# A change to a kernel

A Trainium2 kernel in raw Bass. Each change is traced through the code before it is run; then its result is given, and at the end why.

## The inputs

From the reference program:

~~~python
kernel_name = 'mk_adaln_d1_jaxref_r4_8db7de'
~~~

The reference program's inputs, by name, type and shape:

~~~text
L0_attn_in_features: float32 [8, 512, 256]
L0_attn_q_proj_weight: float32 [256, 256]
L0_attn_k_proj_weight: float32 [256, 256]
L0_attn_v_proj_weight: float32 [256, 256]
L0_attn_o_proj_weight: float32 [256, 256]
L0_ffn_ln_g: float32 [256]
L0_ffn_ln_b: float32 [256]
L0_ffn_wq: float32 [256, 256]
L0_ffn_wk: float32 [256, 256]
L0_ffn_wv: float32 [256, 256]
L0_ffn_wo: float32 [256, 256]
L0_ffn_gate_w: float32 [8, 256]
L0_ffn_w1: float32 [8, 256, 1024]
L0_ffn_b1: float32 [8, 1024]
L0_ffn_w2: float32 [8, 1024, 256]
L0_ffn_b2: float32 [8, 256]
L0_c: float32 [8, 256]
L0_wmod: float32 [256, 1536]
~~~

## The kernel

This version passes the check below. Parts that the changes do not touch are left out, as marked.

~~~python
import itertools
from contextlib import ExitStack
import numpy as np
import concourse.bass as bass
from concourse import mybir
F32 = mybir.dt.float32
BF16 = mybir.dt.bfloat16
I32 = mybir.dt.int32
ALU = mybir.AluOpType
ACT = mybir.ActivationFunctionType
AX_X = mybir.AxisListType.X
P = 128
# ... lines 13 to 20 left out
HEADS = (16, 32)
# ... lines 22 to 29 left out
TILES = 2
TILE_ROWS = 64
PASSES = (2, 1)
MAX_ROW = 61
UNIT_HEADS = 8
GROUP = 4
BATCHES = 8
SUM_COLUMNS = 64
UNITS = ((0, 1), (2, 3, 4, 5))
# ... lines 39 to 44 left out
TURN_SLOT = 1
NEWTON_PIECE = 3 + GUESS_STEPS
LN_PIECES = NEWTON_PIECE + 3
def head_at(k):
    return k // 2 + k % 2 * (GROUP // 2)
# ... lines 50 to 56 stand in the diff
def column_of(a, g, i, k):
    per = GROUP // TILES
    return (g % (UNIT_HEADS // GROUP) * PASSES[a] + i) * per + head_at(k) % per
PIECES = {"ffn_sum": 2, "expert_in": 2, "expert_out": 4}
SLOTS = GROUP
def in_pieces(*item):
    return [(*item, part) for part in range(PIECES[item[0]])]
def one_each(steps):
    return [(step,) for step in steps]
def attention(main, lead, beside, handed=(), hand_on=None, rows_after=(ROWS_AFTER, ROWS_AFTER), sooner={}, with_values=False):
    out, waiting = [], {}
    for at, item in handed:
        waiting.setdefault(at, []).append(item)
    def later(at, item):
        at = sooner.get(item, at)
        if at is not None:
            waiting.setdefault(at, []).append(item)
# ... lines 74 to 76 left out
    for p in range(count):
        steps = lead[p] if p < len(lead) else ()
        for h, half in enumerate((range(2), range(2, SLOTS))):
            if p < len(main):
                for k in half:
                    out.append(("scores", *main[p], k))
            if len(steps) == 2:
                out += [("maxima", *steps[h], k) for k in range(GROUP)]
            elif steps:
                out += [("maxima", *steps[0], k) for k in half]
            ready = [item for k in half for item in waiting.pop((p, k), [])]
            out += sorted(ready, key=lambda item: item[0] != "values")
            for k in half:
                out += beside.pop(p * SLOTS + k, [])
# ... lines 91 to 100 left out
        for off, a, s in steps:
            if s % GROUP == GROUP - 1:
                at = (p + rows_after[a]) * SLOTS + TURN_SLOT
# ... lines 104 to 110 left out
    for slot in sorted(beside):
        assert slot >= count * SLOTS
        out += beside[slot]
    return out
def place(plan, at, items, every=1):
    for n, item in enumerate(items):
        plan.setdefault(at + n * every, []).append(item)
def place_at(plan, ats, items):
    for at, item in zip(ats, items, strict=True):
        plan.setdefault(at, []).extend(in_pieces(*item) if item[0] in PIECES else [item])
def steps_of_attention(off, a):
    return [(off, a, s) for s in range(T_STEPS * HEADS[a] // GROUP)]
def layernorm_items(off, n):
    return [("layernorm", off, n, piece) for piece in range(LN_PIECES)]
def place_norm(plan, ats, off, n):
    place_at(plan, ats, layernorm_items(off, n))
# ... lines 127 to 136 left out
def slot_of(first, n):
    return SLOTS * (first + n // 10) + n % 10
def cluster(b, j, under=()):
    items = [("gelu_table", b, j)]
    for n in range(4):
        items += [*in_pieces("expert_in", b, j, n), ("gelu", b, j, n)]
    return items + list(under)
def norm_under(b, n):
    return layernorm_items(b, n)[2:]
# ... lines 146 to 161 stand in the diff
    main = steps_of_attention(0, 1) + steps_of_attention(2, 0)
    for n in range(1, BATCHES - 2):
        one, two = steps_of_attention(n, 1), steps_of_attention(n + 2, 0)
        main += one[:2 * UNIT_STEPS] + two[:UNIT_STEPS] + one[2 * UNIT_STEPS:] + two[UNIT_STEPS:]
    return main + steps_of_attention(BATCHES - 2, 1) + steps_of_attention(BATCHES - 1, 1)
def main_order():
    return steps_of_attention(0, 0) + steps_of_attention(1, 0) + steps_of_run()
POSITION = {step: n for n, step in enumerate(main_order())}
EXPERT_BANKS = {}
def place_cluster(plan, first, n, b, j, under=()):
    slot = slot_of(first, n)
    place(plan, slot, cluster(b, j, under), 0)
    step = slot // SLOTS + 2 * T_STEPS * HEADS[0] // GROUP
    EXPERT_BANKS[b, j] = "scores%d" % ((GROUP * step + 3) % 3)
def place_expert_out(plan, first, numbers, b, j, k):
    for part, n in enumerate(numbers):
        place(plan, slot_of(first, n), [("expert_out", b, j, k, part)])
def place_units(plan, first, numbers, items):
    for n, item in zip(numbers, items, strict=True):
        place(plan, slot_of(first, n), [item])
def place_pass(plan, first, n):
# ... lines 183 to 185 left out
    place_units(plan, first, (23,), [("head_features", b, 0, 1)])
    place_units(plan, first, (33, 41, 43, 53), out_items(b))
    place_units(plan, first, (191, 231, 231, 243, 281), heads_items(n, 1, 0))
    place_units(plan, first, (271, 301, 301, 321, 351), heads_items(n + 2, 0, 0))
    place_units(plan, first, (421, 441, 441, 463, 491), heads_items(n, 1, 1))
    place_units(plan, first, (71, 73), in_pieces("ffn_sum", e, 0))
    place_units(plan, first, (81, 83), in_pieces("ffn_sum", e, 1))
# ... lines 193 to 253 left out
def place_tail(plan, first):
# ... lines 255 to 259 left out
    place_units(plan, first, (191, 231, 231, 242, 281), heads_items(n, 1, 0))
    place_units(plan, first, (341, 371, 371, 391, 411), heads_items(n, 1, 1))
    place_units(plan, first, (53, 61), in_pieces("ffn_sum", e, 0))
    place_units(plan, first, (63, 71), in_pieces("ffn_sum", e, 1))
# ... lines 264 to 270 left out
    place_units(plan, first, (93, 152, 153), [("load_expert_in", e, 1), ("store_y", e, 0), ("load_expert_out", e, 1)])
    place_units(plan, first, (151, 153), features_items(b, 2))
    place_units(plan, first, (11, 93, 211, 251, 333, 411),
                [("stacks", n, 4), ("stacks", n, 5), *(("stacks", n + 1, u) for u in UNITS[1])])
# ... lines 275 to 278 left out
    place_units(plan, first, (293,), [("load_expert_in", n, 0)])
# ... lines 280 to 282 left out
    place_units(plan, first, (342, 351, 352), [("store_y", n - 1, 1), ("load_gate", n + 1), ("load_expert_out", n, 0)])
    place_units(plan, first, (413, 421), in_pieces("ffn_sum", n, 0))
    place_units(plan, first, (423, 431), in_pieces("ffn_sum", n, 1))
    place_units(plan, first, (442, 433, 433), [("keep_x", n + 1), ("bias_columns", n), ("bias_part", n + 1, 0)])
    place_cluster(plan, first, 433, n, 0)
    place_units(plan, first, (451,), [("load_expert_in", n, 1)])
    place_expert_out(plan, first, (441, 443, 453, 463), n, 0, 0)
    place_expert_out(plan, first, (473, 483, 493, 503), n, 0, 1)
    place_units(plan, first, (512, 513), [("store_y", n, 0), ("load_expert_out", n, 1)])
    place_cluster(plan, first, 523, n, 1)
    place_units(plan, first, (551,), [("load_expert_in", n + 1, 0)])
# ... lines 294 to 299 stand in the diff
    norm = layernorm_items(0, 0)
    start = [("load_x", 0), *norm[:NEWTON_PIECE + 1]]
    norm_1, qk_0 = layernorm_items(1, 0), qk_items(0, 0)
    scale = [*norm[NEWTON_PIECE + 1:]]
    first = [("load_x", 1), *features_items(0, 0)]
    for n, item in enumerate(qk_0):
        first.append(item)
        first += norm_1[n - 3:n - 2] if 3 <= n < 7 else norm_1[4:NEWTON_PIECE + 1] if n == 7 else []
    second = [*v_items(0, 0), ("stacks", 0, 0)]
    before = []
    beside = {}
    place(beside, 4, [("stacks", 0, 1)])
    place(beside, 12, [("ffn_weights", 0)])
    place(beside, 1, norm_1[NEWTON_PIECE + 1:])
    place_at(beside, (5, 7), features_items(1, 0))
    place(beside, 8, [("load_residual", 0), ("load_mod", 0)])
    place_at(beside, (18, 22, 26), qk_items(0, 1)[:3])
# ... lines 317 to 321 left out
    place_at(beside, (1, 7, 9, 13, 17), qk_items(0, 1)[3:])
    place_at(beside, (23, 27, 31, 35), v_items(0, 1))
    place(beside, 22, [("stacks", 1, 0)])
    place(beside, 38, [("stacks", 1, 1)])
    place(beside, 67, [("first_v", 1)])
    place_at(beside, (72, 72), [("head_features", 0, 0, 0), ("head_features", 0, 0, 1)])
    norm_1, norm_2 = layernorm_items(0, 1), layernorm_items(0, 2)
    place_at(beside, (75, 75, 77), out_items(0)[:3])
    place(beside, 77, [norm_1[0], out_items(0)[3]], 0)
    place(beside, 79, norm_1[1:], 0)
    place(beside, 82, [("load_residual", 1), ("load_gate", 0)])
    place(beside, 80, norm_2[:NEWTON_PIECE + 1], 0)
    place(beside, 82, [("load_mod", 1)])
    half = 20
    left = []
    before += attention(main[:half], ahead[FIRST_LEAD:half + FIRST_LEAD + 1], beside, early, left, rows_after=(1, ROWS_AFTER),
                        sooner={("normalise", 0, 0, 3): (17, 3)})
    before += [item for kind in ("values", "sums_out", "max_rows", "store_max", "load_max", "normalise") for at, item in left if item[0] == kind]
    before += norm_2[NEWTON_PIECE + 1:] + features_items(0, 2) + qk_items(1, 0) + [("stacks", 0, 2)]
    beside = {}
    place_at(beside, (1, 3, 5, 7), v_items(1, 0))
    place_at(beside, (9, 11), features_items(0, 1))
    place(beside, 14, [("keep_v", 0), ("keep_x", 0)])
    place(beside, 13, [("stacks", 0, 3)])
    place_at(beside, (22, 30, 30, 37, 45), heads_items(1, 0, 0))
# ... lines 347 to 353 left out
    for n in range(1, BATCHES - 2):
        place_pass(beside, PASS * n, n)
    place_tail(beside, PASS * (BATCHES - 2))
    main = steps_of_run()
    run = attention(main, one_each(main[LEAD:]), beside, handed, with_values=True)
    return (("start", start), ("scale", scale), ("first", first), ("second", second), ("before", before), ("run", run))
# ... lines 360 to 365 stand in the diff
        return ["scores%d" % ((GROUP * POSITION[item[1:4]] + item[4]) % 3)]
    if kind == "values":
# ... lines 368 to 373 stand in the diff
        return [("side", EXPERT_BANKS[item[1:3]])[item[3]]] if item[3] < 2 else []
    return []
BANKS = ("scores0", "scores1", "scores2", "max0", "max1", "max2", "out", "side")
def number_fills(plan):
# ... lines 378 to 380 left out
    for name, items in plan:
        unfinished = set()
        assert len(set(items)) == len(items)
        for item in items:
            if item[0] in PIECES and item[-1]:
                fills[name, item] = fills[name, (*item[:-1], 0)]
                if item[-1] == PIECES[item[0]] - 1:
                    unfinished.remove(fills[name, item][0][0])
# ... lines 389 to 395 stand in the diff
                assert bank not in unfinished, (name, item)
                if item[0] in PIECES:
                    unfinished.add(bank)
                fills[name, item].append((bank, begun[bank]))
# ... lines 400 to 402 left out
def build(nc, x, wq1, wk1, wv1, wo1, ln_g, ln_b, wq2, wk2, wv2, wo2, w1, b1, w2, b2, c, wmod, out):
    _, S, D = x.shape
    E, _, F = w1.shape
    T = S // P
    C = D // P
    FT = F // P
    EXP_TOK = S // 2
# ... lines 410 to 415 stand in the diff
              nc.dram_tensor("k_parts1", (2, C, SLICES, P, S), BF16, kind="Internal").ap()]
    raw_dram = [nc.dram_tensor("out_raw%d" % a, (HEADS[a] // GROUP, P, S), F32, kind="Internal").ap() for a in range(2)]
    inverse_dram = [nc.dram_tensor("inverse%d" % a, (C, HEADS[a] // C, S), F32, kind="Internal").ap() for a in range(2)]
    max_dram = nc.dram_tensor("max_rows", (2, M_PARTS, BLOCK, P // BLOCK, BLOCK), BF16, kind="Internal").ap()
    mod_dram = nc.dram_tensor("mod_rows", (BATCHES, 4 * D), F32, kind="Internal").ap()
    with ExitStack() as ctx:
# ... lines 422 to 425 left out
        def sem(name):
            return ctx.enter_context(nc.semaphore(name))
        region = {b: psum("bank_" + b, [P, 512])[:, :] for b in BANKS}
# ... lines 429 to 431 left out
        q_stack = [sb("q_stack%d" % n, [P, UNIT_HEADS, S], BF16) for n in range(3)]
        k_stack = [sb("k_stack%d" % n, [P, UNIT_HEADS, S], BF16) for n in range(3)]
        probs = [sb("probs%d" % n, [P, GROUP, S]) for n in range(2)]
        v_tile = [sb("v_tile%d" % a, [P, T, HEADS[a], WIDTH[a] + 1]) for a in range(2)]
        w_qkv = [[sb("w%s%d" % (n, a), [P, C, D]) for n in "qkv"] for a in range(2)]
        w_o = [sb("wo%d" % a, [P, C, D]) for a in range(2)]
        w_in = sb("w_in", [P, C, F])
        w_out = sb("w_out", [P, FT, D])
        v_next = sb("v_next", [P, T, HEADS[1], WIDTH[1]])
# ... lines 441 to 443 left out
        x_res = [sb("x_res%d" % n, [P, T, D]) for n in range(2)]
# ... lines 445 to 460 left out
        hidden_T = sb("hidden_T", [P, FT, EXP_TOK])
        y_out = sb("y_out", [P, 2, 2, D])
        mod_bc = sb("mod_bc", [P, 3, D])
        gb_bc = [sb("gb_bc%d" % n, [P, D]) for n in range(2)]
        mod_T = sb("mod_T", [P, 2 * C, BATCHES])
        mod_cur = sb("mod_cur", [P, 2 * C])
        b1_T = sb("b1_T", [P, E * FT])
        b1_cur = sb("b1_cur", [P, 2, FT])
# ... lines 469 to 475 left out
        blank = x_res[1][:, :, :].rearrange("p t d -> p (t d)").bitcast(BF16).rearrange("p (i s) -> p i s", s=S)
        flat_x = expert_xT[:, :, :].rearrange("p c s -> p (c s)")
        c_T = flat_x[:, 0:C * BATCHES].rearrange("p (c b) -> p c b", c=C)
        silu = flat_x[:, C * BATCHES:4 * C * BATCHES].rearrange("p (n c b) -> p n c b", n=3, c=C)
# ... lines 480 to 485 stand in the diff
            return flat_tile.rearrange("p (c d) -> p c d", c=shape[0])
        stage_w = [stage(w_in, C * D * i, (C, D)) for i in range(4)]
        stage_w2 = [stage(w_out, C * D * i, (C, D)) for i in range(2)]
        stage_b1 = stage(w_out, 2 * C * D, (1, P))[:, 0, :]
# ... lines 490 to 492 left out
        drained = {b: sem("drained_" + b) for b in BANKS}
# ... lines 494 to 538 left out
        values_done = [sem("values_done%d" % a) for a in range(2)]
# ... lines 540 to 547 left out
        x1_made = sem("x1_made")
        ffn_scaled = sem("ffn_scaled")
        ffn_x_made = sem("ffn_x_made")
        bias_gated = sem("bias_gated")
# ... lines 552 to 557 stand in the diff
        y_stored = [sem("y_stored%d" % j) for j in range(2)]
        main_names = ("before", "run")
        def number(fill):
            return fill[1]
        def wait(eng, semaphore, value):
            if value > 0:
                eng.wait_ge(semaphore, value)
        def filled_by(name, item):
            return fills[name, item] if (name, item) in fills else fills[name, (*item, 0)]
        def walk(eng, share, names, in_pieces=False):
            for name, items in plan:
                if name not in names:
                    continue
                if not in_pieces:
                    items = [i[:-1] if i[0] in PIECES else i for i in items
                             if i[0] not in PIECES or i[-1] == PIECES[i[0]] - 1]
                for item in items:
                    if item[0] in share:
                        share[item[0]](item[1], filled_by(name, item), *item[2:])
        def previous_qk(a, b):
# ... lines 578 to 588 stand in the diff
        def rows_sent(b, a, g):
            return 16 * M_PARTS * (HEADS[a] // GROUP // 2 * b + g // 2 + 1)
        def rows_stored(b, a, g):
            return 16 * TILES * (HEADS[a] // GROUP // 2 * b + g // 2 + 1)
        def chunk_of(a, g):
            return g * GROUP * C // HEADS[a]
        scaled_order = []
        for b, a, g in group_order:
            if not turned_on_chip(b, a, g) and (b, a, chunk_of(a, g)) not in scaled_order:
                scaled_order.append((b, a, chunk_of(a, g)))
        scaled_number = {chunk: n for n, chunk in enumerate(scaled_order)}
        turned_groups = [[(b, g) for b, a2, g in group_order if a2 == a and turned_on_chip(b, a, g)] for a in range(2)]
        stored_groups = [[[(b, g) for b, a2, g in group_order if a2 == a and g % 2 == n and not turned_on_chip(b, a, g)]
# ... lines 602 to 611 left out
        def buffer_of(u, b):
            return (unit_number[b, u] + 1) % 3
        def buffer_free(u, b):
            at = unit_number[b, u] - 3
            if at < 0:
                return values_done[0], 0
            of, user = unit_order[at]
            a = 0 if user in UNITS[0] else 1
            return values_done[a], steps_of[a] * of + 2 * T * (UNITS[a].index(user) + 1)
        def unit_of(a, h):
            return UNITS[a][h // UNIT_HEADS]
        stack_dmas = [4 + 4, 4 + 4, 2 + 2, 2 + 2, 2 + 2, 2 + 2]
        copies = 2 * len(Q_COPIES)
        steps_of = [T * h // GROUP for h in HEADS]
        def load_stack(eng, b, u, dram, stack, rows):
            a = 0 if u in UNITS[0] else 1
            at = u % 2 * UNIT_HEADS
# ... lines 629 to 638 left out
        def load_first_stack(eng, dram, stack, rows):
# ... lines 640 to 642 left out
            for g in range(UNIT_HEADS // GROUP):
                for i in range(PASSES[0]):
                    at = column_of(0, g, i, 0)
# ... lines 646 to 649 left out
        def newton_step(eng, b, n, part):
            a, y, t = root[:, n, 0, :], rstd[:, n, :], root[:, n, 1, :]
            wait(eng, rstd_made[n], ROOT_STEPS * b + part)
# ... lines 653 to 668 left out
        def _(sp):
            for j in range(2):
                sp.sem_inc(y_stored[j], 1)
            sp.sem_inc(y_made, 1)
            side_fill = {}
            def head_features(b, f, a, cc):
# ... lines 675 to 677 left out
            def ffn_sum(b, f, mc):
                side_fill[1] = f[0]
            def side_read(what):
                if what in side_fill:
                    wait(sp, filled["side"], number(side_fill[what]) + 1)
# ... lines 683 to 695 left out
            def load_gate(b, f):
                wait(sp, y_made, 2 * b - 1)
                sp.dma_start(gb_bc[b % 2][:, :], mod_dram[b, 3 * D:4 * D].partition_broadcast(P)).then_inc(gate_loaded, 16)
                for j in range(2):
                    sp.dma_start(x_res[b % 2][:, 2 * j, :], b2[(b * 2 + j) % E].partition_broadcast(P)).then_inc(gate_loaded, 16)
            hidden_fill = {}
            def expert_in(b, f, j, n):
                hidden_fill[0] = f[0]
            def load_expert_in(b, f, j):
                e = (b * 2 + j) % E
# ... lines 706 to 708 left out
                if b or j:
                    bank, _ = hidden_fill[0]
                    wait(sp, filled[bank], number(hidden_fill[0]) + 1)
                sp.dma_start(w_in[:, :, :], w1[e].rearrange("(c p) n -> p c n", p=P)).then_inc(w_in_loaded, 16)
            def load_expert_out(b, f, j):
                e = (b * 2 + j) % E
# ... lines 715 to 717 left out
                wait(sp, y_made, 2 * b + j + 1)
                sp.dma_start(w_out[:, :, :], w2[e].rearrange("(f p) n -> p f n", p=P)).then_inc(w_out_loaded, 16)
            def qk(b, f, a, t, oc, half):
# ... lines 721 to 723 left out
                dram = (q_dram, k_dram)[t][a][b % 2]
                dst = dram[:, oc * P:(oc + 1) * P, :] if a == 0 else dram[oc]
                dst = dst.rearrange("i p s -> p i s")
# ... lines 727 to 732 stand in the diff
                    wait(sp, parts_stored[a][oc], 16 * copies * (b + 1))
                wait(sp, *buffer_free(u, b))
                if b == 0 and u == 0:
                    sp.wait_ge(blank_in[0], 16 * 2)
                elif b == 0 and u == 1:
                    wait(sp, ones_made, 2)
                elif b == 1 and u == 0:
                    sp.wait_ge(blank_in[1], 16 * 6)
                    sp.wait_ge(ones_made, 3)
                if b == 0 and u == 0:
                    load_first_stack(sp, q_dram, q_stack, TILE_ROWS)
                    return
                load_stack(sp, b, u, q_dram, q_stack, TILE_ROWS)
                if b or u not in (0, 2):
                    load_stack(sp, b, u, k_dram, k_stack, products)
            def sums_out(b, f, a, s):
# ... lines 749 to 755 left out
                wait(sp, drained["out"], group_number[b, a, g] + 1)
                sp.dma_start(raw_dram[a][g], out_raw[:, g % 2, :]).then_inc(raw_stored[a][g % 2], 16)
            def rows_of(a, cc):
                per = HEADS[a] // GROUP // C
                return raw_dram[a][per * cc:per * (cc + 1)].rearrange("g (k r) s -> (g k) r s", k=GROUP)
            def load_sums(b, f, a, cc):
                last = HEADS[a] // GROUP // C * (cc + 1) - 1
                for g in (last - 1, last):
# ... lines 764 to 766 left out
                columns = HEADS[a] // C * S // P
# ... lines 768 to 789 left out
            def load_max(b, f, a, g):
                u = unit_of(a, g * GROUP)
                per, at = GROUP // TILES, column_of(a, g, PASSES[a] - 1, 0)
                wait(sp, max_sent[a][g % 2], rows_sent(b, a, g))
                for t in range(TILES):
                    first = MAX_ROW + t * TILE_ROWS
                    dst = q_stack[buffer_of(u, b)][first:first + M_PARTS, at:at + per, :]
                    src = max_dram[g % 2][:, t * per * T:(t + 1) * per * T].rearrange("m (k c) q j -> m k (c q j)", k=per)
                    sp.dma_start(dst, src).then_inc(max_stored[a][g % 2], 16)
            def store_y(b, f, j):
                wait(sp, y_made, 2 * b + j + 2)
                half = out[b].rearrange("(j t p) d -> j p t d", j=2, p=P)[j]
                sp.dma_start(half, y_out[:, j, :, :]).then_inc(y_stored[j], 16)
            walk(sp, {"load_x": load_x}, ("start",))
            for i, w in enumerate((wq1, wk1)):
# ... lines 805 to 817 left out
            sp.wait_ge(mod_rows_made, 4)
            sp.dma_start(mod_dram[:, :], mod_row[:, :, :].rearrange("b v d -> b (v d)")).then_inc(mod_stored, 16)
            walk(sp, {"load_x": load_x, "load_residual": load_residual, "load_mod": load_mod, "load_gate": load_gate,
# ... lines 821 to 826 stand in the diff
        @block.gpsimd
        def _(pool):
            pool.memset(ident[:, :], 0.0).then_inc(const_made, 1)
# ... lines 830 to 839 left out
            def qk(b, f, a, t, oc, half):
# ... lines 841 to 844 left out
                wait(pool, drained[bank], number(f[0]) + 1)
# ... lines 846 to 852 left out
            def max_rows(b, f, a, g):
                groups = HEADS[a] // GROUP
# ... lines 855 to 869 left out
            def scores(b, f, a, s, k):
# ... lines 871 to 873 left out
                wait(pool, drained[bank], number(f[0]) + 1)
# ... lines 875 to 878 left out
            def ffn_input(b, f, half):
# ... lines 880 to 882 left out
                for t in range(2 * half, 2 * half + 2):
                    wait(pool, ffn_scaled, T * b + t + 1)
                    pool.tensor_tensor(ffn_x[:, t, :], ffn_x[:, t, :], mod_bc[:, 2, :], ALU.add).then_inc(ffn_x_made, 1)
            def attention_out(b, f, t):
                (bank, _), = f
                wait(pool, residual_loaded, 16 * (b + 1))
# ... lines 889 to 895 stand in the diff
                wait(pool, drained[bank], number(f[0]) + 1)
                pool.tensor_tensor(y_out[:, j, :, :], y_out[:, j, :, :], x_res[b % 2][:, 2 * j:2 * j + 2, :], ALU.add)\
                    .then_inc(y_made, 1)
            def bias_part(b, f, piece):
                wait(pool, gate_loaded, 48 * (b + 1))
                res = x_res[b % 2]
# ... lines 902 to 904 left out
                for t in (1, 3, 0, 2):
                    wait(pool, bias_gated, 2 * b + t // 2 + 1)
                    pool.tensor_tensor(res[:, t, :], x1[:, t, :], res[:, t // 2 * 2, :], ALU.add).then_inc(res_made, 1)
# ... lines 908 to 912 left out
            pool.memset(k_stack[0][:, :, :], -1.0).then_inc(ones_made, 1)
            walk(pool, {"layernorm": layernorm, "qk": qk, "max_rows": max_rows, "scores": scores, "ffn_input": ffn_input, "bias_part": bias_part,
                        "attention_out": attention_out, "expert_out": expert_out}, main_names)
        @block.scalar
        def _(act):
# ... lines 918 to 928 left out
            act.dma_start(stage_b1[0:E * FT, :], b1.rearrange("e (f p) -> (e f) p", p=P)).then_inc(b1_in, 16)
# ... lines 930 to 947 left out
            def qk(b, f, a, t, oc, half):
                (bank, n), = f
                wait(act, filled[bank], number(f[0]) + 1)
# ... lines 951 to 956 left out
            def v(b, f, a, t):
                (bank, n), = f
                wait(act, filled[bank], number(f[0]) + 1)
# ... lines 960 to 962 left out
                nc.scalar.activation(dst, region[bank][:, 0:D].rearrange("p (h d) -> p h d", d=d), ACT.Copy)\
                    .then_inc(drained[bank], 1)
            def to_features(b, f, n, cc):
# ... lines 966 to 968 left out
                wait(act, filled[bank], number(f[0]) + 1)
                if n == 1:
                    next_fill[0] = f[0]
                    nc.scalar.activation(ffn_xT_next[:, cc, :], region[bank], ACT.Copy).then_inc(drained[bank], 1)
                else:
                    if b == 0 and cc == 0:
                        act.wait_ge(affine_in, 32)
                    nc.scalar.activation(act_T[:, cc, :], region[bank], ACT.Identity, bias=lnb_T[:, cc:cc + 1],
                                         scale=lng_T[:, cc:cc + 1]).then_inc(drained[bank], 1)
            def scores(b, f, a, s, k):
                q0 = (s % T) * P if CAUSAL[a] else 0
                if k == 0:
                    if POSITION[b, a, s] >= 2:
                        of, other, was = order[POSITION[b, a, s] - 2]
                        wait(act, values_done[other], steps_of[other] * of + was + 1)
                bank, _ = f[0]
                wait(act, filled[bank], number(f[0]) + 1)
                nc.scalar.activation(probs[s % 2][:, head_at(k), q0:S], region[bank][:, q0:S], ACT.Exp,
                                     scale=float(WIDTH[a]) ** -0.5).then_inc(drained[bank], 1)
            def sums_out(b, f, a, s):
                g = s // T
                steps = T * HEADS[a] // GROUP
                wait(act, values_done[a], steps * b + s + 1)
# ... lines 992 to 998 left out
                nc.scalar.activation(out_raw[:, g % 2, :], outb[:, :], ACT.Copy).then_inc(drained["out"], 1)
            def head_features(b, f, a, cc):
                (bank, _), = f
                wait(act, filled[bank], number(f[0]) + 1)
                nc.scalar.activation(heads_T[a][:, cc, :], region[bank], ACT.Copy).then_inc(drained[bank], 1)
            hidden_fill = {}
            def expert_in(b, f, j, n):
# ... lines 1006 to 1009 left out
            def gelu(b, f, j, n):
                bank, _ = hidden_fill[n]
                wait(act, filled[bank], number(hidden_fill[n]) + 1)
                if n == 0:
                    wait(act, b1_made, 2 * (b + 1))
                    wait(act, y_made, 2 * b + j + 1)
# ... lines 1016 to 1018 left out
                ins.then_inc(drained[bank], 1)
            def bias_columns(b, f):
                for j in range(2):
                    e = (b * 2 + j) % E
                    nc.scalar.activation(b1_cur[:, j, :], b1_T[:, e * FT:(e + 1) * FT], ACT.Copy).then_inc(b1_made, 1)
            def first_v(b, f):
                wait(act, values_done[0], steps_of[0] * b)
                wait(act, drained["side"], number(last_v[0]) + 1)
                nc.scalar.activation(v_tile[0][:, :, :, 0:WIDTH[0]], next_values(0), ACT.Copy).then_inc(first_v_kept, 1)
            def keep_v(b, f):
                wait(act, values_done[1], steps_of[1] * b)
                nc.scalar.activation(v_tile[1][:, :, :, 0:WIDTH[1]], v_next[:, :, :, :], ACT.Copy).then_inc(v_kept, 1)
            def ffn_sum(b, f, mc):
                sum_fill[0] = f[0]
            sum_fill, next_fill = {}, {}
            def keep_x(b, f):
                if sum_fill:
                    bank, _ = sum_fill[0]
                    wait(act, drained[bank], number(sum_fill[0]) + 1)
                if next_fill:
                    bank, _ = next_fill[0]
                    wait(act, drained[bank], number(next_fill[0]) + 1)
# ... lines 1041 to 1046 left out
        def _(pe):
# ... lines 1048 to 1064 left out
            def start_fill(f):
                bank, _ = f
                wait(pe, drained[bank], number(f))
# ... lines 1068 to 1079 left out
            def wait_drained(fs, into=None):
                for bank, n in {bank: (bank, n) for bank, n in sorted(fs)}.values():
                    if bank != into:
                        wait(pe, drained[bank], number((bank, n)) + 1)
# ... lines 1084 to 1109 left out
            def maxima(b, f, a, s, k):
# ... lines 1111 to 1125 left out
                for i in range(PASSES[a]):
                    for kk, to in ((k - 1, pair_bank["max"]), (k, bank)):
                        rows, at = tile_rows(kk), column_of(a, g, i, kk)
                        last = i == PASSES[a] - 1
# ... lines 1130 to 1133 left out
            def scores(b, f, a, s, k):
# ... lines 1135 to 1146 left out
                for i in range(PASSES[a]):
                    for kk, to in ((k - 1, pair_bank["scores"]), (k, bank)):
                        rows, at = tile_rows(kk), column_of(a, g, i, kk)
                        last = i == PASSES[a] - 1
# ... lines 1151 to 1154 left out
            def values(b, f, a, s):
                g, kt = s // T, s % T
                q0 = kt * P if CAUSAL[a] else 0
                if kt == 0:
                    start_fill(f[0])
                    if a == 1 and s == 0:
                        wait(pe, v_kept, b + 1)
                    if a == 0 and b == 1 and s == 0:
                        pe.wait_ge(first_v_kept, 1)
                bank, _ = scores_fill[s % 2]
                wait(pe, drained[bank], number(scores_fill[s % 2]) + 1)
                if CAUSAL[a]:
                    wait(pe, masked_made, T * HEADS[a] // GROUP * b + s + 1)
                for k in range(GROUP):
                    ins = pe.matmul(outb[32 * k:32 * k + WIDTH[a] + 1, q0:S], v_tile[a][:, kt, g * GROUP + k, :],
                                    probs[s % 2][:, k, q0:S], start=(kt == 0), stop=(kt == T - 1),
                                    skip_group_check=True)
                ins.then_inc(values_done[a], 1)
            def normalise(b, f, a, g):
                wait(pe, drained["out"], group_number[b, a, g] + 1)
# ... lines 1175 to 1179 left out
            def head_features(b, f, a, cc):
# ... lines 1181 to 1183 left out
                wait(pe, drained[turned], number(turned_fill[a]) + 1)
# ... lines 1185 to 1187 left out
                heads_fill[cc] = f[0]
            heads_fill = {}
            turned_fill = {}
            def normalise_noted(b, f, a, g):
                normalise(b, f, a, g)
# ... lines 1193 to 1199 left out
                    ins = pe.matmul(region[bank][:, 0:D], heads_T[0][:, cc, t * P:(t + 1) * P], w_o[0][:, cc, :],
                                    start=(cc == 0), stop=(cc == C - 1))
                ins.then_inc(filled[bank], 1)
# ... lines 1203 to 1210 stand in the diff
                                start=(cc == 0), stop=(cc == C - 1))
# ... lines 1212 to 1230 stand in the diff
                    ins.then_inc(filled[bank], 1)
# ... lines 1232 to 1245 stand in the diff
            pe.wait_ge(weights_in, 32)
            turn_weight(2, outb)
            turn_weight(3, region["max2"])
            pe.wait_ge(b1_in, 16)
            pe.transpose(region["scores1"][:, 0:E * FT], stage_b1[0:E * FT, :], ident[0:E * FT, 0:E * FT]).then_inc(pro_filled, 1)
            pe.wait_ge(gates_in, 32)
            rows_at = ((region["max0"][0:BATCHES, 0:2 * D], 768, 1280),
                       (region["max1"][0:BATCHES, 0:D], 512, 768), (region["max1"][0:BATCHES, D:2 * D], 1280, 1536))
# ... lines 1254 to 1260 left out
            for k in range(4):
                pe.matmul(outb[:, k * P:(k + 1) * P], zeros, zeros, start=True, stop=True)
            walk(pe, {"v": v}, ("second",), in_pieces=True)
            pe.wait_ge(pro_drained, 9)
            pe.wait_ge(mod_rows_made, 4)
# ... lines 1266 to 1272 stand in the diff
            def first_guess(b, n, part):
                a, y, t = root[:, n, 0, :], rstd[:, n, :], root[:, n, 1, :]
                if part:
                    wait(dve, rstd_made[n], ROOT_STEPS * b + part)
                if part == 0:
                    ins = v.tensor_scalar(a, mean_var[:, n, :, 1], LN_EPS, None, ALU.add)
                elif part == 1:
                    ins = v.tensor_scalar(t.bitcast(I32), a.bitcast(I32), 1, None, ALU.logical_shift_right)
                else:
                    ins = v.tensor_scalar(y.bitcast(I32), t.bitcast(I32), -1.0, float(0x5F3759DF), ALU.mult, ALU.add)
                ins.then_inc(rstd_made[n], 1)
            def scale_and_modulate(half):
# ... lines 1285 to 1287 left out
                for t in range(2 * half, 2 * half + 2):
                    wait(dve, ffn_scaled, t + 1)
                    v.scalar_tensor_tensor(out=ffn_x[:, t, :], in0=ffn_x[:, t, :], scalar=rstd[:, 1, t:t + 1],
                                           in1=mod_bc[:, 2, :], op0=ALU.mult, op1=ALU.add).then_inc(ffn_x_made, 1)
            def layernorm(b, f, n, piece):
# ... lines 1293 to 1295 left out
                elif n == 1 and piece < 2:
                    wait(dve, x1_made, T * b + 2 * piece + 2)
                elif n == 2 and piece < 2:
# ... lines 1299 to 1302 left out
                elif piece == 2:
# ... lines 1304 to 1332 left out
            def to_features(b, f, n, cc):
# ... lines 1334 to 1339 left out
                wait(dve, filled[bank], number(f[0]) + 1)
                if cc == 0:
                    wait(dve, mod_cur_made, b + 1)
                v.tensor_scalar(act_T[:, cc, :], region[bank], mod_cur[:, C + cc:C + cc + 1], mod_cur[:, cc:cc + 1],
                                ALU.mult, ALU.add).then_inc(drained[bank], 1)
            def qk(b, f, a, t, oc, half):
# ... lines 1346 to 1354 left out
                v.tensor_tensor(rest[:, t, cols], region[bank][:, 0:S // 2], parts[t][:, 0, oc, cols], ALU.subtract)\
                    .then_inc(drained[bank], 1)
            last_column = {}
            def maxima(b, f, a, s, k):
                g, qt = s // T, s % T
                bank, _ = f[0]
                wait(dve, filled[bank], number(f[0]) + 1)
                at = head_at(k) * T + qt
                dst = max_column[:, g % 2, at:at + 1]
                last_column[a, g] = f[0]
                if CAUSAL[a]:
                    keys = (qt + 1) * P
                    v.tensor_tensor_reduce(region[bank][:, 0:keys], region[bank][:, 0:keys], causal[:, S - keys:S],
                                           1.0, -3e38, ALU.add, ALU.max, dst).then_inc(drained[bank], 1)
                else:
                    v.tensor_reduce(dst, region[bank], AX_X, ALU.max).then_inc(drained[bank], 1)
            def max_rows(b, f, a, g):
# ... lines 1372 to 1375 left out
                wait(dve, drained[bank], number(last_column[a, g]) + 1)
# ... lines 1377 to 1384 left out
            def normalise(b, f, a, g):
                d = WIDTH[a]
                bank, _ = f[0]
                wait(dve, filled[bank], number(f[0]) + 1)
# ... lines 1389 to 1392 left out
                if last_normalise:
                    was, _ = last_normalise[0]
                    wait(dve, drained[was], number(last_normalise[0]) + 1)
# ... lines 1396 to 1399 left out
                v.tensor_tensor(dst, turned[:, :, :, 0:d], inv.unsqueeze(3).broadcast_to([P, T, GROUP, d]), ALU.mult)\
                    .then_inc(drained[bank], 1)
            def invert(b, f, a, cc):
                n = scaled_number[b, a, cc]
                wait(dve, sums_loaded, 16 * (n + 1))
                columns = HEADS[a] // C * S // P
# ... lines 1406 to 1411 left out
            def attention_out(b, f, t):
                (bank, _), = f
                wait(dve, filled[bank], number(f[0]) + 1)
                if t == 0:
                    wait(dve, mod_loaded, 16 * (b + 1))
                    wait(dve, res_made, T * b)
                v.tensor_tensor(x1[:, t, :], region[bank][:, 0:D], mod_bc[:, 0, :], ALU.mult).then_inc(drained[bank], 1)
            def ffn_sum(b, f, mc):
                (bank, _), = f
                wait(dve, filled[bank], number(f[0]) + 1)
                wait(dve, x_kept, b + 1)
                v.tensor_tensor(expert_xT[:, mc, :], region[bank], ffn_xT[:, mc, :], ALU.add).then_inc(drained[bank], 1)
            def expert_out(b, f, j, k):
                (bank, _), = f
                wait(dve, filled[bank], number(f[0]) + 1)
# ... lines 1427 to 1432 stand in the diff
            dve.wait_ge(silu_exp, 1)
            v.tensor_scalar(silu[:, 1, :, :], silu[:, 0, :, :], 1.0, None, ALU.add).then_inc(silu_step, 1)
            dve.wait_ge(silu_step, 1)
# ... lines 1436 to 1439 left out
            for i, bank in enumerate((region["max0"], region["max1"])):
# ... lines 1441 to 1446 left out
            cols = region["scores1"][:, 0:2 * C * BATCHES].rearrange("p (k b) -> p k b", b=BATCHES)
            v.tensor_copy(mod_T[:, 0:C, :], cols[:, 0:C, :]).then_inc(mod_cols_made, 1)
            v.tensor_scalar(mod_T[:, C:2 * C, :], cols[:, C:2 * C, :], 1.0, None, ALU.add).then_inc(mod_cols_made, 1)
# ... lines 1450 to 1456 left out
            v.tensor_copy(b1_T[:, :], region["scores1"][:, 0:E * FT]).then_inc(pro_drained, 1)
            dve.wait_ge(pro_filled, 8)
            gates = ((0, region["max1"][0:BATCHES, 0:D]), (1, region["max1"][0:BATCHES, D:2 * D]))
# ... lines 1460 to 1468 left out
            for k, row in ((0, 0), (1, 3)):
                v.scalar_tensor_tensor(out=mod_row[:, row, :], in0=gate_tmp[:, k, 0, :], scalar=-1.0,
                                       in1=gate_tmp[:, k, 1, :], op0=ALU.add, op1=ALU.mult).then_inc(mod_rows_made, 1)
            v.tensor_scalar(mod_row[:, 1, :], region["max0"][0:BATCHES, D:2 * D], 1.0, None, ALU.add).then_inc(mod_rows_made, 1)
            v.tensor_copy(mod_row[:, 2, :], region["max0"][0:BATCHES, 0:D]).then_inc(mod_rows_made, 1)
# ... lines 1474 to 1481 left out
def kernel(**inputs):
# ... lines 1483 to 1486 left out
    for name in _INS:
        a = np.ascontiguousarray(inputs[name])
        arrays[f"in_{name}_dram"] = a
        args.append(nc.dram_tensor(f"in_{name}_dram", a.shape, mybir.dt.from_np(a.dtype), kind="ExternalInput").ap())
    for i, (shape, dtype) in enumerate(_OUTS):
        dt = mybir.dt.from_np(np.dtype(dtype))
        args.append(nc.dram_tensor(f"out_{i}_dram", shape, dt, kind="ExternalOutput").ap())
# ... lines 1494 to 1496 left out
~~~

## The check

Each version is built for the chip and then run in the instruction-level simulator with its race detector on. The run must end, and the outputs must be finite and agree with the reference within bounds. A version can fail by a data race, a semaphore race, a deadlock, NaN or inf, wrong values, a read of memory that it has not written, or a refusal by the build. The simulator fills memory that was never written with NaN and refuses most reads of bytes that still belong to an earlier tile.

## Change 1, to the kernel above

~~~diff
--- before.py
+++ after.py
@@ -50,7 +50,7 @@
 def turned_on_chip(b, a, g):
     if a == 0:
         return b == 0 or g >= HEADS[0] // GROUP // 2
-    return b == BATCHES - 1
+    return b == BATCHES - 1 and g >= HEADS[1] // GROUP // 2
 def tile_rows(k):
     first = head_at(k) * TILES // GROUP * TILE_ROWS
     return slice(first, first + TILE_ROWS)
@@ -146,16 +146,13 @@
 def heads_items(b, a, cc):
     return [(kind, b, a, cc) for kind in ("load_sums", "invert", "store_inverse", "load_inverse", "scale_heads")]
 def place_last_experts(plan, b, at):
-    place(plan, at, [("head_features", b, 1, 0), ("head_features", b, 1, 1)], SLOTS)
-    place_at(plan, (at + 2 * SLOTS, at + 3 * SLOTS), [("ffn_sum", b, 0), ("ffn_sum", b, 1)])
-    for j, first in ((0, at + 4 * SLOTS), (1, at + 8 * SLOTS)):
-        plan.setdefault(first, []).extend(cluster(b, j))
-        if j == 0:
-            plan[first].append(("load_expert_in", b, 1))
-        place_at(plan, (first + 2, first + 2 * SLOTS), [("expert_out", b, j, k) for k in range(2)])
-        plan[first + 2 * SLOTS].append(("store_y", b, j))
-        if j == 0:
-            plan[first + 2 * SLOTS].append(("load_expert_out", b, 1))
+    last = plan.setdefault(at, [])
+    last += [("keep_warm", b, 0), ("head_features", b, 1, 1), ("keep_warm", b, 1), ("ffn_sum", b, 0, 1), ("ffn_sum", b, 1, 1)]
+    for j in range(2):
+        last += cluster(b, j)
+        for k in range(2):
+            last += in_pieces("expert_out", b, j, k)
+        last.append(("store_y", b, j))
 PASS = T_STEPS * (HEADS[0] + HEADS[1]) // GROUP
 UNIT_STEPS = T_STEPS * UNIT_HEADS // GROUP
 def steps_of_run():
@@ -294,6 +291,9 @@
     place_expert_out(plan, first, (531, 533, 543, 553), n, 1, 0)
     place_expert_out(plan, first, (563, 573, 583, 593), n, 1, 1)
     place_units(plan, first, (571, 602, 603), [("bias_columns", n + 1), ("store_y", n, 1), ("load_expert_out", n + 1, 0)])
+    place_units(plan, first, (511, 533, 533, 561, 583), heads_items(n + 1, 1, 0))
+    place_units(plan, first, (521, 522), [("load_last_in", n + 1), ("load_last_out", n + 1)])
+    place_units(plan, first, (613, 623), [("ffn_sum", n + 1, 0, 0), ("ffn_sum", n + 1, 1, 0)])
     place_last_experts(plan, n + 1, SLOTS * (first + 2 * T_STEPS * HEADS[1] // GROUP) + 3)
     EXPERT_BANKS[n + 1, 0] = EXPERT_BANKS[n + 1, 1] = "scores2"
 def sections():
@@ -360,6 +360,7 @@
 EARLY_NAMES = ("first", "second", "before")
 EARLY_BANKS = dict(zip(features_items(0, 0) + qk_items(0, 0) + v_items(0, 0), itertools.cycle(("side", "scores0", "scores2"))))
 EARLY_BANKS.update(zip(features_items(0, 2) + qk_items(1, 0), itertools.cycle(("side", "max0", "max1", "max2"))))
+LAST_BANKS = {(0, 0): "out", (0, 1): "scores0", (1, 0): "out", (1, 1): "scores0"}
 def banks_of(item, name):
     kind = item[0]
     if kind == "scores":
@@ -368,6 +369,12 @@
         return ["out"] if item[3] % 4 == 0 else []
     if name in EARLY_NAMES and item in EARLY_BANKS:
         return [EARLY_BANKS[item]]
+    if item[:2] == ("head_features", BATCHES - 1) and item[2]:
+        return ["out"]
+    if item[:3] == ("ffn_sum", BATCHES - 1, 1) or item[0] == "keep_warm":
+        return []
+    if kind == "expert_out" and item[1] == BATCHES - 1:
+        return [LAST_BANKS[item[2:4]]]
     if kind in ("head_features", "attention_out", "to_features", "qk", "v", "ffn_sum", "expert_out"):
         return ["side"]
     if kind == "expert_in":
@@ -389,7 +396,7 @@
                 continue
             fills[name, item] = []
             banks = banks_of(item, name)
-            if item[0] in ("maxima", "normalise") or item[0] == "expert_in" and item[3] >= 2:
+            if item[0] in ("maxima", "normalise") or item[0] == "expert_in" and item[3] >= 2 or item[:3] == ("ffn_sum", BATCHES - 1, 1):
                 banks = ["max%d" % (turned % 3)]
                 turned += 1
             for bank in banks:
@@ -410,6 +417,11 @@
     assert S == 512 and D == 256 and T == 4 and C == 2 and EXP_TOK == 256
     plan = sections()
     fills = number_fills(plan)
+    order = main_order()
+    group_order = [(b, a, s // T) for b, a, s in order if s % T == 0]
+    group_number = {group: n for n, group in enumerate(group_order)}
+    unit_order = [(b, UNITS[a][g * GROUP // UNIT_HEADS]) for b, a, g in group_order if g * GROUP % UNIT_HEADS == 0]
+    unit_number = {unit: n for n, unit in enumerate(unit_order)}
     q_dram = [nc.dram_tensor("q_parts0", (2, SLICES, D, S), BF16, kind="Internal").ap(),
               nc.dram_tensor("q_parts1", (2, C, SLICES, P, S), BF16, kind="Internal").ap()]
     k_dram = [nc.dram_tensor("k_parts0", (2, SLICES, D, S), BF16, kind="Internal").ap(),
@@ -480,6 +492,13 @@
         zeros = causal[:, 0:P // 2].bitcast(BF16)
         mod_row = hidden_T[0:BATCHES, 0:4, :]
         gate_tmp = hidden_T[0:BATCHES, 4:8, :].rearrange("b (k i) d -> b k i d", k=2)
+        last_free = (unit_number[BATCHES - 1, UNITS[1][1]] + 1) % 3
+        w_in_last = q_stack[last_free][:, :, :].rearrange("p h s -> p (h s)").bitcast(F32).rearrange("p (c n) -> p c n", c=C)
+        w_out_last = k_stack[last_free][:, :, :].rearrange("p h s -> p (h s)").bitcast(F32).rearrange("p (f n) -> p f n", f=FT)
+        def w_in_of(b, j):
+            return w_in_last if (b, j) == (BATCHES - 1, 1) else w_in
+        def w_out_of(b, j):
+            return w_out_last if (b, j) == (BATCHES - 1, 1) else w_out
         def stage(tile, at, shape):
             n = shape[0] * shape[1]
             flat_tile = tile[:, :, :].rearrange("p a s -> p (a s)")[:, at:at + n]
@@ -552,6 +571,7 @@
         res_made = sem("res_made")
         w_in_loaded = sem("w_in_loaded")
         w_out_loaded = sem("w_out_loaded")
+        last_loaded = [sem("last_%s_loaded" % n) for n in ("in", "out")]
         b1_made = sem("b1_made")
         y_made = sem("y_made")
         spare_written = sem("spare_written")
@@ -578,11 +598,6 @@
             if a == 0:
                 return (1, b - 1) if b > 1 else (0, b)
             return (0, b + 2) if b + 2 <= BATCHES else (1, b)
-        order = main_order()
-        group_order = [(b, a, s // T) for b, a, s in order if s % T == 0]
-        group_number = {group: n for n, group in enumerate(group_order)}
-        unit_order = [(b, UNITS[a][g * GROUP // UNIT_HEADS]) for b, a, g in group_order if g * GROUP % UNIT_HEADS == 0]
-        unit_number = {unit: n for n, unit in enumerate(unit_order)}
         def groups_ago(b, a, g, n):
             at = group_number[b, a, g] - n
             return group_order[at] if at >= 0 else None
@@ -727,6 +742,14 @@
                 for at, (part, n, again) in zip(FIRST_SLICES[a], (Q_COPIES, K_COPIES)[t], strict=True):
                     src = parts[t][:, part:part + 1, oc, :].broadcast_to([P, n, S]) if again else parts[t][:, part:part + n, oc, :]
                     sp.dma_start(dst[:, at:at + n, :], src).then_inc(parts_stored[a][oc], 16)
+            def last_weights_free(b):
+                wait(sp, values_done[1], steps_of[1] * b + 2 * T * 2)
+            def load_last_in(b, f):
+                last_weights_free(b)
+                sp.dma_start(w_in_last, w1[(b * 2 + 1) % E].rearrange("(c p) n -> p c n", p=P)).then_inc(last_loaded[0], 16)
+            def load_last_out(b, f):
+                last_weights_free(b)
+                sp.dma_start(w_out_last, w2[(b * 2 + 1) % E].rearrange("(f p) n -> p f n", p=P)).then_inc(last_loaded[1], 16)
             def stacks(b, f, u):
                 a = 0 if u in UNITS[0] else 1
                 for oc in (range(2) if a == 0 else ((u - 2) // 2,)):
@@ -821,6 +844,7 @@
                       "load_expert_in": load_expert_in, "load_expert_out": load_expert_out, "qk": qk,
                       "stacks": stacks, "store_max": store_max, "load_max": load_max, "expert_in": expert_in, "store_y": store_y,
                       "sums_out": sums_out, "load_sums": load_sums, "store_inverse": store_inverse, "load_inverse": load_inverse,
+                      "load_last_in": load_last_in, "load_last_out": load_last_out,
                       "head_features": head_features, "attention_out": attention_out, "ffn_sum": ffn_sum}, main_names)
             for j in range(2):
                 sp.wait_ge(y_stored[j], 16 * BATCHES + 1)
@@ -889,7 +913,7 @@
                 wait(pool, drained[bank], number(f[0]) + 1)
                 pool.tensor_tensor(x1[:, t, :], x1[:, t, :], x_again[:, t, :], ALU.add).then_inc(x1_made, 1)
             def expert_out(b, f, j, k):
-                if k == 0:
+                if k == 0 or b == BATCHES - 1:
                     return
                 (bank, _), = f
                 wait(pool, res_made, T * (b + 1))
@@ -1203,8 +1227,9 @@
             def ffn_sum(b, f, mc, cc):
                 (bank, _), = f
                 if cc == 0:
+                    start_fill(f[0])
+                if heads_fill:
                     wait_drained(heads_fill.values(), bank)
-                    start_fill(f[0])
                 if (b, 1, cc) in scaled_number:
                     wait(pe, heads_made, scaled_number[b, 1, cc] + 1)
                 ins = pe.matmul(region[bank], w_o[1][:, cc, mc * P:(mc + 1) * P], heads_T[1][:, cc, :],
@@ -1212,19 +1237,25 @@
                 if cc == C - 1:
                     ins.then_inc(filled[bank], 1)
                 sum_fill[mc] = f[0]
+            def keep_warm(b, f, part):
+                for k in range(8):
+                    pe.matmul(region["scores2"][:, 0:P], zeros, zeros, start=True, stop=True)
             sum_fill = {}
             hidden_fill = {}
             def expert_in(b, f, j, n, k):
                 (bank, _), = f
                 if n == 0 and k == 0:
-                    wait(pe, w_in_loaded, 16 * (2 * b + j + 1))
+                    if (b, j) == (BATCHES - 1, 1):
+                        pe.wait_ge(last_loaded[0], 16)
+                    else:
+                        wait(pe, w_in_loaded, 16 * (2 * b + j + 1))
                     if j == 0:
                         wait_drained(sum_fill.values(), bank)
                 if k == 0:
                     start_fill(f[0])
                 ft = 2 * n + k
                 for cc in range(C):
-                    ins = pe.matmul(region[bank][:, k * EXP_TOK:(k + 1) * EXP_TOK], w_in[:, cc, ft * P:(ft + 1) * P],
+                    ins = pe.matmul(region[bank][:, k * EXP_TOK:(k + 1) * EXP_TOK], w_in_of(b, j)[:, cc, ft * P:(ft + 1) * P],
                                     expert_xT[:, cc, j * EXP_TOK:(j + 1) * EXP_TOK],
                                     start=(cc == 0), stop=(cc == C - 1))
                 if k == 1:
@@ -1232,14 +1263,18 @@
                 hidden_fill[n] = f[0]
             def expert_out(b, f, j, k, part):
                 (bank, _), = f
+                if k == 0:
+                    hidden_bank, _ = hidden_fill[part]
+                    wait(pe, drained[hidden_bank], number(hidden_fill[part]) + 1)
                 if part == 0:
-                    if k == 0:
+                    if k == 0 and (b, j) == (BATCHES - 1, 1):
+                        pe.wait_ge(last_loaded[1], 16)
+                    elif k == 0:
                         wait(pe, w_out_loaded, 16 * (2 * b + j + 1))
-                        wait_drained(hidden_fill.values(), bank)
                     start_fill(f[0])
                 for ft in range(2 * part, 2 * part + 2):
                     ins = pe.matmul(region[bank][:, 0:D], hidden_T[:, ft, k * P:(k + 1) * P],
-                                    w_out[:, ft, :], start=(ft == 0), stop=(ft == FT - 1))
+                                    w_out_of(b, j)[:, ft, :], start=(ft == 0), stop=(ft == FT - 1))
                 if part == 3:
                     ins.then_inc(filled[bank], 1)
             walk(pe, {"to_features": to_features_noted, "qk": qk}, ("first",), in_pieces=True)
@@ -1266,7 +1301,7 @@
             walk(pe, {"to_features": to_features_noted, "qk": qk, "v": v, "maxima": maxima,
                       "scores": scores, "values": values, "normalise": normalise_noted,
                       "head_features": head_features, "attention_out": attention_out, "ffn_sum": ffn_sum,
-                      "expert_in": expert_in, "expert_out": expert_out}, main_names, in_pieces=True)
+                      "expert_in": expert_in, "expert_out": expert_out, "keep_warm": keep_warm}, main_names, in_pieces=True)
         @block.vector
         def _(dve):
             v = nc.vector
@@ -1427,6 +1462,12 @@
                 if k == 0:
                     wait(dve, y_stored[j], 16 * b + 1)
                 v.tensor_tensor(y_out[:, j, k, :], region[bank][:, 0:D], gb_bc[b % 2][:, :], ALU.mult).then_inc(drained[bank], 1)
+                if b == BATCHES - 1:
+                    wait(dve, res_made, T * (b + 1))
+                    wait(dve, drained[bank], number(f[0]) + 1)
+                    ins = v.tensor_tensor(y_out[:, j, k, :], y_out[:, j, k, :], x_res[b % 2][:, 2 * j + k, :], ALU.add)
+                    if k == 1:
+                        ins.then_inc(y_made, 1)
             for n in (buffer_of(0, 0), buffer_of(1, 0)):
                 v.memset(k_stack[n][:, :, :], -1.0).then_inc(ones_made, 1)
             walk(dve, {"layernorm": layernorm}, ("start",))
~~~

### Trace

1. Hunks in order.
 - `turned_on_chip`: batch 7, layer 1, only groups 4 to 7 stay on chip.
 - `place_last_experts`: one slot holds `keep_warm`, `head_features(7,1,1)`, second `ffn_sum` pieces, both clusters and all `expert_out` pieces.
 - Tail: `heads_items(7,1,0)`, `load_last_in/out`, first `ffn_sum` pieces.
 - `banks_of`, `LAST_BANKS`, `number_fills`: banks `out`, `scores0` and `max*` for batch 7.
 - `build`: numbering tables move up; views `w_in_last`, `w_out_last` in `q_stack`/`k_stack`; semaphores `last_loaded`.
 - Sync queue: two weight loads. Pool: `expert_out` returns early for batch 7.
 - PE: `ffn_sum` waits, `keep_warm`, weight selection, per-part hidden waits. DVE: the residual add for batch 7.

2. Do the weight views fit? `gate_tmp` takes `hidden_T[..., 4:8, :]` and four parts cover two `ft` each, so FT = 8 and F = 1024. `w_in` is 2·1024·4 = 8192 bytes per partition, `w_out` is 8·256·4 = 8192, and a stack is 8·512·2 = 8192. The shapes agree.

3. Is the stack buffer dead at the load? `last_free` equals `buffer_of(3, 7)`. Units 4 and 5 follow unit 3, and batch 7 layer 1 is last in `steps_of_run`, so the next user of that buffer would be three units on and does not exist. The load waits for `values_done[1]` ≥ 32·7 + 16 = 240, the values of step 15, which is the last of unit 3 (steps 8 to 15). Scores and maxima of unit 3 precede these values on PE, and the Trainium skill says matmuls complete in program order. Their operand DMAs had landed before those reads. Closed by `last_weights_free`.

4. Can that wait block the sync queue for ever? The run has 352 steps and the tail starts at 288. Slot 521 is step 340, that is batch 7 step 20; step 15 is 335. The stacks were placed by 411, step 329. Nothing printed that values 335 need is placed after 340. No cycle shows.

5. The off-chip half: chunk 0 is groups 0 to 3, ending at step 336. `load_sums` at 511 is step 339, the same distance as 191 in earlier passes. `invert` is at 533, `store_inverse` 533, `load_inverse` 561, scaling 583. `scaled_number` now includes (7,1,0), so `wait(pe, heads_made, scaled_number[b, 1, cc] + 1)` fires for cc = 0. Bodies of the scaling and raw-store waits are left out; their tables are recomputed from the same predicate.

6. `head_features(7,1,1)` moved from 4·352 + 7 to 4·352 + 3. Could it precede normalise of group 7? The final loop asserts `slot >= count * SLOTS` and appends the remaining slots afterwards; 1411 is beyond 352·4 = 1408. Flushing of leftover `waiting` lies in lines left out just before that loop. If `count` is 352, as the step count suggests, both positions follow the flush equally.

7. Fill numbers. `ffn_sum(7,0,0)` at step 349 opens `side`; no printed item takes `side` until it finishes, since `head_features` now takes `out`. `ffn_sum(7,1,0)` at step 350 opens some `max` bank. Only normalise of groups 6 and 7 can remain, hence at most two more rotations among three banks, and the assertion holds. Keys exist for `keep_warm` and the loads because `fills[name, item] = []` is set.

8. Does `keep_warm` overwrite undrained scores? It has no wait. The last step has POSITION 383: 4·383 mod 3 = 2, so k = 0..3 use scores2, 0, 1, 2. The last fill of scores2 is k = 3. `values` for that step waits for `drained[bank]` of `scores_fill`, ahead of `keep_warm` on PE. ACT has then read the bank. The operand `zeros` is a constant view in `causal`. Any later fill of scores2 is PE after PE, with start set. Closed.

9. `ffn_sum` on PE. For cc = 0, `start_fill` waits for the bank, and older `heads_fill` entries are already drained. For cc = 1, `heads_fill[1]` is the `out` fill, number 96 after 96 groups; ACT's copy into `heads_T` raises `drained["out"]` to 97. For mc 0 `into` is side, so `out` is awaited; for mc 1 both are. No wait asks for the open side fill. `expert_in(7,0)` waits for the max bank by `wait_drained` and side by `start_fill`.

10. `out` and `scores0` for `expert_out`: head features is drained by ACT before PE refills `out`; DVE then increments. The chain through PE keeps mixed increments ordered. Fills alternate, and `start_fill` awaits the DVE read, so no bank is shared between PE and DVE at once.

11. Hidden waits: part p reads `hidden_T` pieces 2p and 2p+1, which `gelu` p writes. Each k = 0 part waits for its own `hidden_fill[part]`; k = 1 comes later on PE. For part 0 the side wait precedes the new fill. Counters only rise, so reuse of a bank cannot falsify a wait.

12. DVE add: the product raises `drained[bank]`, then DVE waits for number + 1 before reading `y_out`, and for `res_made` ≥ 32, which batch 7 completes. PE may refill the PSUM bank then, but the add reads only SBUF. Only k = 1 raises `y_made`. Does `store_y` see k = 0? The skill calls the VectorE queue strict FIFO, and the k = 0 add stands before the k = 1 product whose completion is awaited. That DRAIN is no visibility fence concerns reads issued before completion; here the last add's completion is signalled. This is the thinnest ordering.

13. `y_made` has three producers. Sync's 1 plus Pool's 14 give 15; `gelu(7,0)` waits for 15, and DVE's first increment depends on that gelu. So 16 means expert (7,0) done; `gelu(7,1)` and `store_y(7,0)` wait for 16, `store_y(7,1)` for 17. `hidden_T` reuse is covered. `y_out` reuse is covered by `y_stored[j]` ≥ 113.

14. Stale bookkeeping: sync stores a max fill in `side_fill[1]` after mc 1, but only `store_y` follows, and it does not call `side_read`. `w_in_loaded` stops at 16·15, the last value awaited.

15. Forecast: no printed line breaks. The riskiest new access is the weight DMA into `q_stack[last_free]`, closed by `wait(sp, values_done[1], steps_of[1] * b + 2 * T * 2)`. Remaining doubt is over the left-out flush, the scaling waits and the unsignalled k = 0 add. A pass is expected.

Verdict before the run: it passes the check (chance of passing: 77 in 100).

### Result

The version deadlocked.

~~~text
DeadlockException: Deadlock detected!
simulate(): machine quiescent with 12 timeline(s) still parked — deadlock:
  Core 0: ACT waits for PE, PE waits for ACT.
  Core 0: ACT is stuck at I-9236 (Activation, kernel.py:1027): filled_out (Sem106) is 1 and must be >= 97. PE I-20717 (Matmult, kernel.py:1276) would add 1, but comes 28 instructions after I-20678, where PE is stuck; 1 more instruction would add to it. What has yet to be added would bring it only to 3.
  Core 0: PE is stuck at I-20678 (Matmult, kernel.py:1235): drained_out (Sem114) is 96 and must be >= 97. ACT I-9236 (Activation, kernel.py:1027) would add 1, but ACT is stuck at it; 2 more instructions would add to it.
  Core 0: PL is stuck at I-25713 (EventSemaphore, just after kernel.py:921): barrier_Pool_Activation_PE_DVE_SP_gather (Sem96) is 0 and must be >= 4. ACT I-25704 (Drain, just after kernel.py:1041) would add 1, but comes 23 instructions after I-9236, where ACT is stuck; 3 more instructions would add to it.
  Core 0: SP is stuck at I-2086 (DMACopy, kernel.py:825): y_made (Sem214) is 15 and must be >= 16. DVE I-25687 (TensorTensor, kernel.py:1468) would add 1, bu
~~~

## Trying a fix

ACT waits for `filled_out` >= 97 and finds 1; PE waits in `ffn_sum` for `drained_out` >= 97, which ACT's blocked copy would supply. The message is cut in its SP line. `number` counts every fill of `out`: 8 batches times 12 groups give 96 `values` fills, so `head_features(7,1,1)` is 96. But `values` signals only `values_done`, never `filled["out"]`; the head features raise it to 1, and two `expert_out` fills only to 3. The new `return ["out"]` in `banks_of` set this off; `LAST_BANKS` repeats it in DVE `expert_out`. Waits on `filled["out"]` must therefore leave the 96 silent fills out, while `drained["out"]` keeps its numbers, because ACT raises it for each group. Adjusting the two readers keeps the banks and adds no signal.

~~~diff
--- before.py
+++ after.py
@@ -580,4 +580,7 @@
         def number(fill):
             return fill[1]
+        def filled_count(fill):
+            bank, n = fill
+            return n + 1 - (len(group_order) if bank == "out" else 0)
         def wait(eng, semaphore, value):
             if value > 0:
@@ -1024,5 +1027,5 @@
             def head_features(b, f, a, cc):
                 (bank, _), = f
-                wait(act, filled[bank], number(f[0]) + 1)
+                wait(act, filled[bank], filled_count(f[0]))
                 nc.scalar.activation(heads_T[a][:, cc, :], region[bank], ACT.Copy).then_inc(drained[bank], 1)
             hidden_fill = {}
@@ -1459,5 +1462,5 @@
             def expert_out(b, f, j, k):
                 (bank, _), = f
-                wait(dve, filled[bank], number(f[0]) + 1)
+                wait(dve, filled[bank], filled_count(f[0]))
                 if k == 0:
                     wait(dve, y_stored[j], 16 * b + 1)
~~~

The three signalled fills of `out` are 96, 97 and 98, so their readers now wait for 1, 2 and 3, exactly what PE supplies. PE's waits on `drained["out"]` stay at 97 and above and are met in turn. Other banks keep their counts. The remaining risk is what the deadlock hid: the unsignalled k = 0 add before `store_y`, and the reused weight buffers. A pass is more likely than not. Chance of passing: 83 in 100.

The patched version passed the check.

The run confirms that filled counts of 1, 2 and 3 for `out` are reachable, and no second fault showed; the patched version was not run on a chip. The patch cures the fault and gives up nothing of the change. For `out`, `filled_count` is right only for fills after all the `values` groups. The forecast's "PE's waits on `drained["out"]` stay at 97 and above" is false of `normalise`, which waits for `group_number[b, a, g] + 1`, at most 96.

## Why change 1 failed

A wait for a fill's number plus one, `number(f[0]) + 1`, works only if every numbered fill of that bank, up to and including the awaited one, raises the semaphore waited on. Before the change the attention groups filled `out`, and `sums_out` awaits `values_done`, so the mismatch met no printed reader. A chip would be harmed too: the wait can never be met, and the Trainium skill's page on debugging hangs names unsatisfiable semaphore waits as a cause of hangs. The failing version on a chip: not run.

The trace in hindsight. Step 9 went wrong. It found that "`heads_fill[1]` is the `out` fill, number 96" and went on to "ACT's copy into `heads_T` raises `drained["out"]` to 97", without asking what starts that copy. The copy's own wait and the single increment at the end of `values` are both printed. Listing who raises `filled["out"]` before the tail finds none of the 96 fills. Step 10 repeats the assumption for `expert_out`: it looked at drains and refills of `out`, not at the `filled` wait on DVE. Step 15's "no printed line breaks" falls with them.

In step 5, the last step of chunk 0 is 335, as step 4 has it; 336 is the step after it. Step 13's count of 15 for `y_made` agrees with the message. The order of the k = 0 add in step 12 was doubted, but no fault was named there; the patched version keeps those lines.

To carry over. When a change moves an item to another PSUM bank, check that every earlier numbered fill of that bank raises each semaphore, filled or drained, that a wait compares with the fill number, or that the awaited count leaves out the fills that do not. Where earlier fills signal only through another semaphore and the count still includes them, the awaited fill does not meet the wait; if the refill of the bank waits for that reader, as here, the wait is unreachable.
